# A change to a kernel

A Trainium2 kernel in Tile for eight cores. Each change is traced through the code before it is run; then its result is given, and at the end why.

## The inputs

From the reference program:

~~~python
kernel_name = 'mk_macaron_d1_jaxref_r8_d9d753'
~~~

The reference program's inputs, by name, type and shape, before any split over the cores:

~~~text
L0_attn_x: bfloat16 [32, 256, 128]
L0_attn_Wq: bfloat16 [128, 128]
L0_attn_Wk: bfloat16 [128, 128]
L0_attn_Wv: bfloat16 [128, 128]
L0_attn_Wo: bfloat16 [128, 128]
L0_attn_bo: bfloat16 [128]
L0_ffn_ln1_g: bfloat16 [128]
L0_ffn_ln1_b: bfloat16 [128]
L0_ffn_Wqkv: bfloat16 [128, 384]
L0_ffn_Wproj: bfloat16 [128, 128]
L0_ffn_ln2_g: bfloat16 [128]
L0_ffn_ln2_b: bfloat16 [128]
L0_ffn_Wgate: bfloat16 [128, 8]
L0_ffn_W1: bfloat16 [8, 128, 512]
L0_ffn_b1: bfloat16 [8, 512]
L0_ffn_W2: bfloat16 [8, 512, 128]
L0_ffn_b2: bfloat16 [8, 128]
~~~

## The kernel

This version passes the check below. Parts that the changes do not touch are left out, as marked.

~~~python
import math
import ml_dtypes
import numpy as np
import concourse.bass as bass
from concourse import mybir
from concourse.kernels.custom_comms.mesh import tile_mesh_allgather_device
dt = mybir.dt
AF = mybir.ActivationFunctionType
ALU = mybir.AluOpType
AX = mybir.AxisListType
F32, F16, BF16 = dt.float32, dt.float16, dt.bfloat16
GROUP = [list(range(8))]
EPS = 1e-5
CAPACITY = 2048.0
def input_shard_spec():
    return {}
def _f32_consts():
    p = np.arange(128)
    f = (p % 64) // 8 % 4
    inv = (1.0 / 10000.0 ** (np.arange(0, 8, 2, dtype=np.float32) / np.float32(8.0))).astype(np.float32)
    ang = np.arange(256, dtype=np.float32)[None, :] * inv[f][:, None]
    cos, sin = np.cos(ang), np.sin(ang)
    sc = np.float32(1.0 / math.sqrt(8.0))
    expw = np.tile(8.0 - np.arange(8, dtype=np.float32), (128, 1))
    return np.concatenate([cos * sc, sin * sc, cos, sin, expw], axis=1).astype(np.float32)
def _bf16_consts():
    p = np.arange(128)
    ident = np.eye(128)
    tri = (p[:, None] <= p[None, :]).astype(np.float64)
    ones = np.ones((128, 128))
    return np.concatenate([ident, tri, ones], axis=1).astype(ml_dtypes.bfloat16)
BIG = 60000.0
def _f16_consts():
    sel = np.zeros((128, 4, 2, 64))
    for hp in range(2):
        sel[48 + hp, :, hp, :] = 1.0
    r = np.arange(64)
    sel[64:, :, :] = BIG * np.eye(64)[:, None, None, :]
    tq = np.zeros((128, 64))
    tk = np.zeros((128, 64))
    tq[64:] = -BIG * (r[None, :] < r[:, None])
    tk[64:] = -BIG * (r[None, :] > r[:, None])
    return np.concatenate([sel.reshape(128, 512), tq, tk], axis=1).astype(np.float16)
# ... lines 44 to 46 left out
    def __init__(self, prio, gen, t, last):
        self.prio, self.gen, self.t, self.last, self.req = prio, gen, t, last, None
class Order:
    HOP, TABLE, BIAS = 0.2, 1.3, 0.15
    def __init__(self, tokens):
        self.free = {"pe": 0.0, "act": 0.0, "dve": 0.0, "pool": 0.0, "sp": 0.0}
        self.tokens = {k: [(0.0, f"{k}{i}") for i in range(n)] for k, n in tokens.items()}
        self.procs, self.cur, self.table = [], None, None
    def spawn(self, prio, gen):
        c = self.cur
        p = Proc(prio, gen, c.t if c else 0.0, c.last if c else None)
        self.procs.append(p)
        self.step(p, None)
    def step(self, p, value):
        keep, self.cur = self.cur, p
        try:
            p.req = p.gen.send(value)
        except StopIteration:
            self.procs.remove(p)
        self.cur = keep
    def delay(self, d):
        self.cur.t += d
    def fire(self, ev):
        ev.t = self.cur.t
    def put(self, token):
        self.tokens[token.rstrip("0123456789")].append((self.cur.t, token))
    def run(self):
        while self.procs:
            moved = True
            while moved:
                moved = False
                for p in list(self.procs):
                    if isinstance(p.req, Event) and p.req.t is not None:
                        p.t = max(p.t, p.req.t)
                        p.req = None
                        self.step(p, None)
                        moved = True
            best = None
            for p in self.procs:
                if p.req is None or isinstance(p.req, Event):
                    continue
                fastest = None
                for opt in p.req if isinstance(p.req, list) else (p.req,):
                    eng, d, tok, table = (opt + (None, None))[:4]
                    start = max(p.t + (0.0 if p.last == eng else self.HOP), self.free[eng])
                    if tok:
                        if not self.tokens[tok]:
                            continue
                        start = max(start, min(self.tokens[tok])[0] + self.HOP)
                    end = start + d + (self.BIAS if eng == "dve" else 0.0)
                    if fastest is None or end < fastest[0]:
                        fastest = (end, start, eng, d, tok, table)
                if fastest and (best is None or (fastest[1], p.prio) < best[0]):
                    best = ((fastest[1], p.prio), p) + fastest[2:]
            if best is None:
                assert not self.procs, [(p.prio, p.gen.__name__) for p in self.procs]
                return
            (start, _), p, eng, d, tok, table = best
            if table and table != self.table:
                self.table = table
                d += self.TABLE
            got = eng
            if tok:
                got = min(self.tokens[tok])
                self.tokens[tok].remove(got)
                got = got[1]
            p.t = self.free[eng] = start + d
            p.last = eng
            self.step(p, got)
def kernel(tc, ins, outs):
    nc = tc.nc
    V, S, G, T = nc.vector, nc.scalar, nc.gpsimd, nc.tensor
    out = outs[0]
    PS = bass.MemoryType.PSUM
    cf_d = nc.inline_tensor(_f32_consts(), name="cf32")
    cb_d = nc.inline_tensor(_bf16_consts(), name="cbf16")
    rk_d = nc.inline_tensor(
        np.repeat((np.arange(8)[None, :] < np.arange(8)[:, None]).astype(np.float32), 8, axis=1), name="rkmask"
    )
    ch_d = nc.inline_tensor(_f16_consts(), name="cf16")
    with (
        tc.manual_schedule(engines={mybir.EngineType.PE, mybir.EngineType.Activation, mybir.EngineType.DVE, mybir.EngineType.Pool}),
        tc.tile_pool(name="const", bufs=1) as cp,
        tc.tile_pool(name="state", bufs=1) as sp,
        tc.tile_pool(name="work", bufs=1) as wp,
        tc.tile_pool(name="small", bufs=3) as mp,
        tc.tile_pool(name="psum", bufs=1, space=PS) as psp,
    ):
        cb = cp.tile([128, 128 * 3], BF16, name="cb")
        nc.scalar.dma_start(out=cb[:], in_=cb_d[:, :])
        xin = [cp.tile([128, 4, 128], BF16, name=f"xin{j}") for j in range(2)]
        pid = nc.sync.partition_id()
        def load_x(j):
            xd = ins["L0_attn_x"][bass.ds(pid * 2 + 16 * j, 2), :, :].rearrange("b (q p) d -> p (b q) d", p=128)
            nc.sync.dma_start(out=xin[j][:], in_=xd)
        load_x(0)
        rows = cp.tile([36, 128], BF16, name="rows")
        for i, k in enumerate(["L0_ffn_ln1_g", "L0_ffn_ln1_b", "L0_ffn_ln2_g", "L0_ffn_ln2_b"]):
            nc.sync.dma_start(out=rows[32 + i : 33 + i, :], in_=ins[k][:].rearrange("(o d) -> o d", o=1))
        nc.sync.dma_start(out=rows[0:32, :], in_=ins["L0_ffn_b1"][:, :].rearrange("e (c f) -> (e c) f", f=128))
        wqkv = cp.tile([128, 384], BF16, name="wqkv")
        nc.scalar.dma_start(out=wqkv[:], in_=ins["L0_ffn_Wqkv"][:, :])
        ch = cp.tile([128, 640], F16, name="ch")
        nc.scalar.dma_start(out=ch[:], in_=ch_d[:, :])
        cf = cp.tile([128, 1024 + 8], F32, name="cf")
        nc.scalar.dma_start(out=cf[:], in_=cf_d[:, :])
        load_x(1)
        wproj = cp.tile([128, 128], BF16, name="wproj")
        nc.sync.dma_start(out=wproj[:], in_=ins["L0_ffn_Wproj"][:, :])
        wg = cp.tile([128, 8], BF16, name="wg")
        nc.sync.dma_start(out=wg[:], in_=ins["L0_ffn_Wgate"][:, :])
        bo = cp.tile([1, 128], BF16, name="bo")
        wa = cp.tile([128, 4, 128], BF16, name="wa")
        b2 = cp.tile([32, 4, 128], BF16, name="b2")
        rkm = cp.tile([128, 64], F32, name="rkm")
        w1 = cp.tile([128, 8, 512], BF16, name="w1")
        w2 = cp.tile([128, 8, 4, 128], BF16, name="w2")
        def load_rest():
            for e in range(0, 8, 2):
                yield ("sp", 1.0)
                nc.sync.dma_start(
                    out=w1[:, e : e + 2, :], in_=ins["L0_ffn_W1"][e : e + 2, :, :].rearrange("e d f -> d e f")
# ... lines 169 to 174 left out
            G.memset(b2[:], 0.0)
            yield ("sp", 3.0)
            for t in range(4):
                nc.sync.dma_start(out=b2[8 * t : 8 * t + 8, t, :], in_=ins["L0_ffn_b2"][:, :])
            nc.sync.dma_start(out=rkm[:], in_=rk_d[bass.ds(pid, 1), :].to_broadcast([128, 64]))
            yield ("sp", 2.5)
            for i, k in enumerate(["L0_attn_Wq", "L0_attn_Wk", "L0_attn_Wv", "L0_attn_Wo"]):
                nc.sync.dma_start(out=wa[:, i, :], in_=ins[k][:, :])
            nc.sync.dma_start(out=bo[:], in_=ins["L0_attn_bo"][:].rearrange("(o d) -> o d", o=1))
            O.delay(2.0)
            yield ("pool", 1.5)
            for j in range(2):
# ... lines 187 to 196 left out
        qd = [cp.tile([128, 2, 8, 256], F16, name=f"qd{j}") for j in range(3)]
        kz = [cp.tile([128, 8, 4, 2, 64], F16, name=f"kz{j}") for j in range(3)]
        kd = [cp.tile([128, 2, 8, 256], F16, name=f"kd{j}") for j in range(3)]
        qz = [cp.tile([128, 8, 4, 2, 64], F16, name=f"qz{j}") for j in range(3)]
        zsel = ch[:, 0:512].rearrange("p (o c) -> p o c", o=1).to_broadcast([128, 8, 512])
        def clear_copy(d):
            G.memset(d[:, 1, :, :].rearrange("p a t -> p (a t)").bitcast(F32), 0.0)
        def set_mask(eng, d, c0):
            m = ch[:, c0 : c0 + 64].rearrange("p (o c) -> p o c", o=1).to_broadcast([128, 32, 64])
            eng(d[:, 0, :, :].rearrange("p a (b t) -> p (a b) t", t=64), m)
        def set_select(eng, d):
            eng(d[:].rearrange("p a b h t -> p (a b h t)").rearrange("p (u c) -> p u c", c=512), zsel)
        nhalf = cp.tile([128, 8], F32, name="nhalf")
        V.memset(nhalf[:], -0.5)
        euler = cp.tile([128, 32], F32, name="euler")
        V.memset(euler[:], math.e)
        for d in (kd[0], kd[1]):
            clear_copy(d)
        id16 = cp.tile([128, 128], F16, name="id16")
        V.tensor_copy(id16[:], idb)
        id32 = cp.tile([128, 128], F32, name="id32")
        V.tensor_copy(id32[:], idb)
        scr = [nc.dram_tensor(f"scr{i}", [2, 2, 3, 8, 8, 256], F16) for i in range(12)]
        mscr = [nc.dram_tensor(f"mscr{i}", [2, 8, 4, 64], F16) for i in range(12)]
        vz = [cp.tile([128, 2, 4, 8, 18], F16, name=f"vz{j}") for j in range(2)]
        prob = [cp.tile([128, 6 * 512], F16, name=f"prob{i}") for i in range(2)]
        cols = cp.tile([128, 36], F32, name="cols")
        b1c = cols[:, 0:32].rearrange("p (e c) -> p e c", e=8)
        g1c, be1c, g2c, be2c = (cols[:, 32 + i : 33 + i] for i in range(4))
        perm = lambda a: a.rearrange("p (h i c) -> p h i c", h=2, i=8)
        wqr = cp.tile([128, 4, 128], BF16, name="wqr")
        wvf = cp.tile([128, 128], BF16, name="wvf")
        wap = cp.tile([128, 2, 128], BF16, name="wap")
        wv5 = wqkv[:].rearrange("p (c h s i) -> p s h i c", h=2, s=3, i=8)
        O = Order({"m": 2, "st": 3, "mx": 2, "po": 1, "front": 2, "ln": 2, "wv": 2})
        table = lambda n: [Event() for _ in range(n)]
        ready_m, ready_s, ready_v, ready_w = table(3), table(3), Event(), Event()
        fed, sent_hi, sent, loaded, filled, max_done, maxed, score_done = (table(12) for _ in range(8))
        valued = table(12)
        def bank(tok, shape, dtype=F32):
            return psp.tile(shape, dtype, tag=tok, name=tok)
        def prepare():
            O.delay(3.5)
            yield ("dve", 0.6)
            set_mask(V.tensor_copy, kd[0], 576)
            O.delay(2.0)
            tok = yield ("pe", 0.2, "m")
            prow = bank(tok, [128, 36], BF16)
            T.transpose(prow[:], rows[:], idb[0:36, 0:36])
            yield ("dve", 0.1)
            V.tensor_copy(cols[:], prow[:])
            prow = None
            O.put(tok)
            for j in (1, 0):
                yield ("dve", 0.9)
                r = perm(wqr[:, 2 * j + 1, :])
                for hp in range(2):
                    V.tensor_copy(perm(wqr[:, 2 * j, :])[:, hp, :, :], wv5[:, j, hp, :, :])
                    V.tensor_scalar(
# ... lines 256 to 281 left out
            set_mask(V.tensor_copy, qd[0], 512)
            yield ("act", 3.5)
            set_select(S.copy, kz[0])
            O.fire(ready_s[0])
            yield ("pool", 2.4)
            clear_copy(qd[1])
            clear_copy(kd[2])
            yield ("dve", 0.6)
            set_mask(V.tensor_copy, qd[1], 512)
            yield ("act", 3.5)
            set_select(S.copy, kz[1])
            O.fire(ready_s[1])
            yield ("pool", 4.0)
            set_mask(G.tensor_copy, kd[2], 576)
            yield ("act", 3.5)
            set_select(S.copy, qz[2])
            O.fire(ready_m[2])
            yield ("pool", 6.0)
            clear_copy(qd[2])
            set_mask(G.tensor_copy, qd[2], 512)
            for t_ in prob:
                G.memset(t_[:, 2048:3072].bitcast(F32), 0.0)
            yield ("act", 3.5)
            set_select(S.copy, kz[2])
            O.fire(ready_s[2])
        x = [sp.tile([128, 4, 128], F32, name=f"x{j}") for j in range(2)]
        xn = [sp.tile([128, 4, 128], F32, name=f"xn{j}") for j in range(2)]
        h2 = [sp.tile([128, 512], F16, name=f"h2_{j}") for j in range(2)]
        h2lo = [sp.tile([128, 512], F16, name=f"h2lo_{j}") for j in range(2)]
        saved = sp.tile([128, 8, 4, 128], F16, name="saved")
        def stats(src, double, k):
            yield ("dve", 0.4)
            st = wp.tile([128, 2, 6], F32, tag="bst" + k, name="bst")
            mv = wp.tile([128, 2, 2], F32, tag="mv" + k, name="mv")
            ve = wp.tile([128, 2, 2], F32, tag="ve" + k, name="ve")
            r = wp.tile([128, 2, 2], F32, tag="r" + k, name="r")
            for t in range(2):
                V.bn_stats(st[:, t, :], src[:, t, :])
            O.delay(0.1)
            yield ("dve", 0.15)
            for t in range(2):
                V.bn_aggr(mv[:, t, :], st[:, t, :])
            O.delay(0.1)
            yield ("dve", 0.15)
            V.tensor_scalar(out=ve[:, 0, :], in0=mv[:, :, 1], scalar1=EPS, scalar2=None, op0=ALU.add)
            if double:
                V.tensor_scalar(
                    out=ve[:, 1, :], in0=mv[:, :, 1], scalar1=1.0 + EPS, scalar2=EPS * EPS, op0=ALU.mult, op1=ALU.add
                )
            n = 2 if double else 1
            yield ("pool", 0.98 if double else 0.66)
            G.tensor_tensor(
                out=r[:, 0:n, :], in0=ve[:, 0:n, :], in1=nhalf[:, 0 : 2 * n].rearrange("p (a t) -> p a t", t=2), op=ALU.pow
            )
            return mv, r, ve[:, 1, :]
        def normalize(dst, src, mv, r, vec, k):
            yield ("dve", 0.1)
            nm = wp.tile([128, 2], F32, tag="nmr" + k, name="nmr")
            V.scalar_tensor_tensor(out=nm[:], in0=mv[:, :, 0], scalar=-1.0, in1=r, op0=ALU.mult, op1=ALU.mult)
            vec = (yield [("act", 0.78), ("dve", 0.6)]) == "dve"
            for t in range(2):
                if vec:
# ... lines 344 to 349 left out
        def turned(src, d32, gcol, bcol, vec):
            tok = yield ("pe", 0.3, "m")
            p = bank(tok, [128, 256])
            for t in range(2):
                T.transpose(p[:, 128 * t : 128 * t + 128], src[:, t, :], id32[:])
            vec = (yield [("act", 0.47), ("dve", 0.45)]) == "dve"
            if vec:
                if gcol is not None:
                    V.tensor_scalar(out=d32[:], in0=p[:], scalar1=gcol, scalar2=bcol, op0=ALU.mult, op1=ALU.add)
                else:
                    V.tensor_copy(d32[:], p[:])
            elif gcol is not None:
                S.activation(d32[:], p[:], AF.Identity, bias=bcol, scale=gcol)
            else:
                S.copy(d32[:], p[:])
            p = None
            O.put(tok)
        copy_on = {"dve": V.tensor_copy, "act": S.copy, "pool": G.tensor_copy}
        def split(hi, lo, d32, vec):
            copy_on[(yield [("dve", 0.2), ("act", 0.28)])](hi, d32[:])
            (V if (yield [("dve", 0.35), ("pool", 0.65)]) == "dve" else G).tensor_tensor(out=lo, in0=d32[:], in1=hi, op=ALU.subtract)
        SC = 1.0 / math.sqrt(8.0)
        GATHER = 8.0
        flat = lambda a: a.rearrange("p (o f) -> p o f", o=1)
        def front(A, b, vec):
# ... lines 375 to 378 left out
            src = A["src"][j][:, 2 * bb : 2 * bb + 2, :]
            k = yield ("dve", 0.0, "front")
            W = lambda shape, dtype, tag: wp.tile(shape, dtype, tag=tag + k, name=tag)
            mv, r, w_ = yield from stats(src, rope, k)
            xh = xn[j][:, 2 * bb : 2 * bb + 2, :] if rope else W([128, 2, 128], F32, "xh")
            yield from normalize(xh, src, mv, r[:, 1 if rope else 0, :], vec, k)
            if rope:
                A["scale"][b] = mp.tile([128, 2], F32, tag=f"scale{b}", name="scale")
# ... lines 387 to 391 left out
            yield from turned(xh, d32, g1c if rope else None, be1c, vec)
            h16, hlo = W([128, 256], F16, "h16"), W([128, 256], F16, "hlo")
            yield from split(h16[:], hlo[:], d32, vec)
            hl = W([128, 2, 3, 256], F16, "hl")
            sd = scr[idx]
            def send(w, a, b_):
                for hp in range(2):
                    yield ("sp", 0.5)
                    nc.sync.dma_start(
                        out=sd[w, hp, a:b_, :, :, :].rearrange("s i c t -> (i c) s t"),
                        in_=hl[64 * hp : 64 * hp + 64, w, a:b_, :],
                    )
            def lower(w, hi32, f):
                lo = hl[:, w, 1 if w else 2, :]
                if f is not None:
                    yield ("dve", 0.34)
                    V.scalar_tensor_tensor(out=lo, in0=hi32[0][:, w, :], scalar=f, in1=hl[:, w, 0, :], op0=ALU.mult, op1=ALU.subtract)
                else:
                    e_ = V if (yield [("dve", 0.35), ("pool", 0.65)]) == "dve" else G
                    e_.tensor_tensor(out=lo, in0=hi32, in1=hl[:, w, 0, :], op=ALU.subtract)
                copy_on[(yield [("dve", 0.13), ("pool", 0.35), ("act", 0.28)])](hl[:, w, 2 if w else 1, :], hl[:, w, 0, :])
# ... lines 413 to 437 left out
            else:
# ... lines 439 to 444 left out
                for w in (1, 0):
                    f = 1.0 if w else SC
                    if (yield [("dve", 0.33), ("act", 0.28)]) == "dve":
                        V.tensor_scalar(out=hl[:, w, 0, :], in0=p[:, w, :], scalar1=f, scalar2=None, op0=ALU.mult)
                    else:
# ... lines 450 to 452 left out
                def rest(tok):
                    for w in (1, 0):
                        yield from lower(w, held, 1.0 if w else SC)
                        if w == 0:
                            held.clear()
                            O.put(tok)
                        yield gate[w]
                        yield from send(w, 1, 3)
                        O.fire(gate[2 + w])
                O.spawn(O.cur.prio, rest(tok))
                for w in (1, 0):
                    yield from send(w, 0, 1)
# ... lines 465 to 468 left out
            if idx < 4:
                yield ready_v
            tok = yield ("pe", 0.15, "m")
            pv = bank(tok, [128, 2, 128])
            for t in range(2):
# ... lines 474 to 476 left out
            for hp in range(2):
                for kp in range(2):
                    copy_on[(yield [("dve", 0.2), ("act", 0.16)])](
                        vz[j][64 * hp : 64 * hp + 64, bb, kp::2, :, 9 * hp : 9 * hp + 8],
                        pv[64 * kp : 64 * kp + 64, :, :].rearrange("p k (c h i) -> p k c h i", h=2, i=8)[:, :, :, hp, :],
                    )
            pv = None
            O.put(tok)
            O.fire(valued[idx])
            for w in (1, 0):
                yield gate[2 + w]
            O.fire(sent[idx])
            O.put(k)
        def loads(idx):
            yield sent_hi[idx]
# ... lines 492 to 494 left out
            yield ready_m[n]
            O.delay(1.6)
            for hp in range(2):
                yield ("sp", 0.4)
                nc.sync.dma_start(
                    out=kd[n][8 * hp : 8 * hp + 8, :, :, :].rearrange("p c a t -> p c (a t)"),
                    in_=flat(sd[1, hp, 0, :, :, :].rearrange("i c t -> i (c t)")).to_broadcast([8, 2, 2048]),
                )
                yield ("sp", 0.55)
                nc.sync.dma_start(
                    out=qz[n][8 * hp : 8 * hp + 8, :, :, hp, :],
                    in_=sd[0, hp, 0, :, :, :].rearrange("i c (b t) -> i c b t", b=4),
                )
            O.delay(2.0)
            O.fire(loaded[idx])
        def loads_s(idx):
            yield sent[idx]
            yield loaded[idx]
            if idx >= 3:
                yield score_done[idx - 3]
            n, sd = idx % 3, scr[idx]
            yield ready_s[n]
            O.delay(1.6)
            yield ("sp", 0.4)
            nc.sync.dma_start(
                out=qd[n][0:48, :, :, :].rearrange("p c a t -> p c (a t)"),
                in_=flat(sd[0, :, :, :, :, :].rearrange("h s i c t -> (h s i) (c t)")).to_broadcast([48, 2, 2048]),
            )
            for hp in range(2):
                yield ("sp", 0.55)
                nc.sync.dma_start(
                    out=kz[n][24 * hp : 24 * hp + 24, :, :, hp, :],
                    in_=sd[1, hp, :, :, :, :].rearrange("s i c (b t) -> (s i) c b t", b=4),
                )
            O.delay(2.2)
            O.fire(filled[idx])
        def maxima():
            for idx in range(12):
                yield loaded[idx]
                raw = mp.tile([128, 2, 5, 8], F32, tag="raw", name="raw")
                box = []
                for n in range(10):
                    tok = yield ("pe", 0.27, "mx")
                    O.cur.prio = 10 * idx
                    O.spawn(10 * idx, reduce_bank(tok, idx, n, max_bank(tok, idx, n), raw, box))
                O.fire(max_done[idx])
        def max_bank(tok, idx, n):
            m_ = idx % 3
            gg, p = divmod(n, 5)
            mx = bank(tok, [128, 512])
            jobs = [(p, 3, 0), (p, 2, 256), (p, 0, 448)] if p < 4 else [(c, 1, 128 * c) for c in range(4)]
            for x_, (c, i, o) in enumerate(jobs):
                c += 4 * gg
                lw = qz[m_][:, c, i, :, :].rearrange("p h t -> p (h t)")
                if i:
                    T.matmul(
                        mx[:, o : o + 64 * i], lw, kd[m_][:, 1, c, 0 : 64 * i], start=x_ == 0, stop=False
                    )
                t0 = 64 * i
                T.matmul(
                    mx[:, o + 64 * i : o + 64 * i + 64], lw, kd[m_][:, 0, c, t0 : t0 + 64],
                    start=False, stop=x_ == len(jobs) - 1,
                )
            return mx
        def reduce_bank(tok, idx, n, mx, raw, box):
            gg, p = divmod(n, 5)
            yield ("dve", 0.6)
            V.tensor_reduce(
                out=raw[:, gg, p, :], in_=mx[:].rearrange("p (s k) -> p s k", k=64), axis=AX.X, op=ALU.max, negate=True
            )
            mx = None
            O.put(tok)
            box.append(n)
            if len(box) < 10:
                return
            O.delay(0.1)
            yield ("dve", 0.4)
            nm = mp.tile([128, 2, 4, 4], F16, tag="nm", name="nm")
            V.tensor_copy(nm[:, :, :, 0], raw[:, :, 0:4, 7])
            V.tensor_reduce(out=nm[:, :, :, 3], in_=raw[:, :, 0:4, 0:4], axis=AX.X, op=ALU.min)
            V.tensor_reduce(out=nm[:, :, :, 2], in_=raw[:, :, 0:4, 4:7], axis=AX.X, op=ALU.min)
            V.tensor_reduce(
                out=nm[:, :, :, 1], in_=raw[:, :, 4, :].rearrange("p g (c s) -> p g c s", s=2), axis=AX.X, op=ALU.min
            )
            ms = mscr[idx]
            tok = yield ("pe", 0.1, "m")
            pn = bank(tok, [32, 128], F16)
            T.transpose(pn[:], nm[:].rearrange("p g c i -> p (g c i)"), id16[:])
            e_ = yield [("act", 0.16), ("dve", 0.13)]
            nmT = wp.tile([32, 128], F16, tag=f"nmT{idx % 6}", name="nmT")
            copy_on[e_](nmT[:], pn[:])
            pn = None
            O.put(tok)
            if idx >= 3:
                yield score_done[idx - 3]
            yield ready_s[idx % 3]
            yield ("pool", 0.55)
            G.dma_start(
                out=ms[:, :, :, :].rearrange("h c i q -> (c i) h q"), in_=nmT[:].rearrange("p (h q) -> p h q", h=2)
            )
            O.delay(1.7)
            yield ("pool", 0.55)
            G.dma_start(
                out=qd[idx % 3][48:50, :, :, :].rearrange("p c a t -> p c (a t)"),
                in_=flat(ms[:, :, :, :].rearrange("h c i q -> h (c i q)")).to_broadcast([2, 2, 2048]),
            )
            O.delay(2.6)
            O.fire(maxed[idx])
        def score_bank(tok, idx, gg, p):
            m_ = idx % 3
            st = bank(tok, [128, 512])
            if p < 4:
                jobs = [(p, 0, 0, 1, 0), (p, 0, 1, 3, 64), (p, 1, 2, 2, 256), (p, 2, 2, 1, 384), (p, 2, 3, 1, 448)]
            else:
                jobs = [(c, kb, kb, 1, 128 * c + 32 * (kb - 1)) for c in range(4) for kb in (1, 3)]
            for x_, (c, kb, qb, n, o) in enumerate(jobs):
                c += 4 * gg
                t0 = 64 * qb
                T.matmul(
                    st[:, o : o + 64 * n], kz[m_][:, c, kb, :, :].rearrange("p h t -> p (h t)"),
                    qd[m_][:, 0 if kb == qb else 1, c, t0 : t0 + 64 * n], start=x_ == 0, stop=x_ == len(jobs) - 1,
                )
            return st
        def exp_bank(tok, st, p, pr, box, done):
            yield ("act", 0.48, None, "exp")
            if p < 4:
                S.activation(pr[:, 512 * p : 512 * p + 512], st[:], AF.Exp)
            else:
                zp = pr[:, 2048:3072].rearrange("p (s z q) -> p s z q", z=2, q=64)
                S.activation(zp[:, :, 1, :], st[:].rearrange("p (s q) -> p s q", q=64), AF.Exp)
            st = None
            O.put(tok)
            box.append(p)
            if len(box) == 5:
                O.fire(done)
        def pv_pair(b, gg, p, pr, po):
            j, bb = divmod(b, 2)
            c = 4 * gg + p
            o, z = 512 * p, 2048 + 256 * p
            first = c == 0
            for qt, kb, o_ in (
                (0, 0, o), (0, 1, z), (1, 0, o + 128), (1, 1, o + 256), (1, 2, o + 384), (1, 3, z + 128),
            ):
                T.matmul(
                    po[:, qt, c, :], pr[:, o_ : o_ + 128], vz[j][:, bb, kb, c, :], start=first, stop=c == 7 and kb == 3,
                )
                first = False
        used = [[Event(), Event()]]
        def scores(A):
            expd = [[Event(), Event()] for _ in range(4)]
            weighed = table(8)
            O.spawn(O.cur.prio, weigh(A, expd, weighed))
            before = A["before"]
            if before is not None:
                yield before
            for b in range(4):
# ... lines 651 to 684 left out
        def weigh_end(A, b, tok, po):
# ... lines 686 to 688 left out
            rl = wp.tile([128, 2, 16, 1], F32, tag="rl" + k, name="rl")
# ... lines 690 to 692 left out
            on = wp.tile([128, 2, 16, 8], F16, tag="on" + k, name="on")
# ... lines 694 to 701 left out
            oT = wp.tile([128, 256], F16, tag="oT" + k, name="oT")
# ... lines 703 to 717 left out
        def tl(tag, dtype=F32):
            return mp.tile([128, 4, 8], dtype, tag=tag, name=tag)
        bc = lambda a: a.rearrange("p (t o) -> p t o", o=1).to_broadcast([128, 4, 8])
        ew = expw.rearrange("p (o e) -> p o e", o=1).to_broadcast([128, 4, 8])
        def onehot(src, mxv, tag):
# ... lines 723 to 730 left out
            wm = mp.tile([128, 4], F32, tag=tag + "m", name=tag + "m")
# ... lines 732 to 738 left out
        def route(j, box, tok, mkb, ge, exp_ok):
# ... lines 740 to 746 left out
            mx1 = mp.tile([128, 4], F32, tag="mx1", name="mx1")
# ... lines 748 to 754 left out
            def power():
                if exp_ok():
                    yield ("act", 0.12)
                    S.activation(ee[:], ex[:], AF.Exp)
                else:
                    yield ("pool", 5.5)
                    G.tensor_tensor(out=ee[:], in0=euler[:].rearrange("p (t e) -> p t e", t=4), in1=ex[:], op=ALU.pow)
                O.fire(powered)
# ... lines 763 to 769 left out
            mx2 = mp.tile([128, 4], F32, tag="mx2", name="mx2")
# ... lines 771 to 774 left out
            mkb[j] = mp.tile([128, 4, 8], BF16, tag=f"mkb{j}", name="mkb")
            V.tensor_tensor(out=mkb[j][:], in0=oh1[:], in1=oh2[:], op=ALU.add)
            def gates():
                yield powered
                yield ("dve", 0.1)
                sm = mp.tile([128, 4], F32, tag="sm", name="sm")
# ... lines 781 to 783 left out
                rs_ = mp.tile([128, 4], F32, tag="rs_", name="rs_")
# ... lines 785 to 787 left out
                g_ = mp.tile([128, 4, 8], F32, tag=f"ge{j}", name="ge")
# ... lines 789 to 796 left out
        def ffn(ly, finish, src):
            A = {
# ... lines 799 to 802 left out
            turned_ = table(4)
            def emit(b, box, tok):
                j, bb = divmod(b, 2)
                xs = xn[j][:, 2 * bb : 2 * bb + 2, :]
# ... lines 807 to 813 left out
                box.clear()
                O.put(tok)
                O.spawn(O.cur.prio, after(b, j, bb, xs, cs))
            def after(b, j, bb, xs, cs):
                vec = b == 3
                k = yield ("dve", 0.0, "ln")
                mv, r, _ = yield from stats(xs, False, k)
                xh = wp.tile([128, 2, 128], F32, tag="xh" + k, name="xh")
                yield from normalize(xh, xs, mv, r[:, 0, :], vec, k)
                d32 = wp.tile([128, 256], F32, tag="d32" + k, name="d32")
                yield from turned(xh, d32, g2c, be2c, vec)
                yield from split(h2[j][:, cs], h2lo[j][:, cs], d32, vec)
                O.put(k)
                O.fire(turned_[b])
                if bb == 0:
                    return
                yield turned_[b - 1]
                tok = yield ("pe", 0.15, "m")
                pg = bank(tok, [128, 4, 8])
                for t in range(4):
                    ts_ = slice(128 * t, 128 * t + 128)
                    T.matmul(pg[:, t, :], h2[j][:, ts_], wg[:], start=t == 0, stop=False)
                for t in range(4):
                    ts_ = slice(128 * t, 128 * t + 128)
                    T.matmul(pg[:, t, :], h2lo[j][:, ts_], wg[:], start=False, stop=t == 3)
                O.spawn(O.cur.prio, settle(j))
                box, pg = [pg], None
                yield from route(j, box, tok, mkb, ge, lambda: not A["gelu"])
                O.fire(masked[j])
            A["emit"], masked = emit, table(2)
            def settle(j):
                yield masked[j]
                tok = yield ("pe", 0.1, "m")
                tot = bank(tok, [128, 8])
                for t in range(4):
                    T.matmul(tot[:], oneb, mkb[j][:, t, :], start=t == 0, stop=t == 3)
                yield ("dve", 0.1)
                mine = mp.tile([128, 8], F32, tag="mine", name="mine")
                V.tensor_copy(mine[:], tot[:])
                tot = None
                O.put(tok)
                every = mp.tile([128, 8, 8], F32, tag=f"every{j}", name="every")
                tile_mesh_allgather_device(tc, every[:], mine[:], "R p f -> S p R f", replica_groups=GROUP)
                t_gather = O.cur.t + GATHER
                tok = yield ("pe", 0.1, "m")
                pc = bank(tok, [128, 4, 8])
                T.matmul(pc[:], trib, mkb[j][:], start=True, stop=False)
                for d in range(1, 4):
                    T.matmul(pc[:, d:4, :], oneb, mkb[j][:, 0 : 4 - d, :], start=False, stop=d == 3)
                yield ("dve", 0.1)
                cn = mp.tile([128, 4, 8], F32, tag=f"cn{j}", name="cn")
                V.tensor_copy(cn[:], pc[:])
                pc = None
                O.put(tok)
                O.cur.t = max(O.cur.t, t_gather)
                yield ge["done"][j]
                if j == 0:
                    yield ("dve", 0.25)
                    A["room"] = mp.tile([128, 8], F32, tag="room", name="room")
                    V.tensor_reduce(out=A["room"][:], in_=every[:].rearrange("p r e -> p e r"), axis=AX.X, op=ALU.add)
                    V.tensor_scalar(
                        out=A["room"][:], in0=A["room"][:], scalar1=-1.0, scalar2=CAPACITY, op0=ALU.mult, op1=ALU.add
                    )
                yield ("dve", 0.14)
                wev = mp.tile([128, 8, 8], F32, tag="wev", name="wev")
                V.tensor_tensor(out=wev[:], in0=every[:], in1=rkm[:].rearrange("p (r e) -> p r e", r=8), op=ALU.mult)
                O.delay(0.12)
                yield ("dve", 0.14)
                off = mp.tile([128, 8], F32, tag="off", name="off")
                V.tensor_reduce(out=off[:], in_=wev[:].rearrange("p r e -> p e r"), axis=AX.X, op=ALU.add)
                O.delay(0.12)
                yield ("dve", 0.08)
                lim = mp.tile([128, 1, 8], F32, tag="lim", name="lim")
                if j == 0:
                    V.tensor_scalar(out=lim[:, 0, :], in0=off[:], scalar1=-1.0, scalar2=CAPACITY, op0=ALU.mult, op1=ALU.add)
                else:
                    V.tensor_tensor(out=lim[:, 0, :], in0=A["room"][:], in1=off[:], op=ALU.subtract)
                O.delay(0.12)
                yield ("dve", 0.1)
                keep = tl("keep")
                V.tensor_tensor(out=keep[:], in0=cn[:], in1=lim[:].to_broadcast([128, 4, 8]), op=ALU.is_le)
                O.delay(0.12)
                yield ("dve", 0.1)
                gk = mp.tile([128, 4, 8], F32, tag=f"gk{j}", name="gk")
                V.tensor_tensor(out=gk[:], in0=ge[j][:], in1=keep[:], op=ALU.mult)
                kept[j] = gk
                aside, A["aside"][j] = A["aside"][j], []
                def put_in():
                    for e in aside:
                        yield ("dve", 1.05)
                        combine(j, e, saved[:, e, :, :])
                    O.fire(A["emptied"][j])
                O.spawn(O.cur.prio + 1, put_in())
                tok = yield ("pe", 0.13, "m")
                pgt = bank(tok, [32, 128])
                T.transpose(pgt[:], gk[:].rearrange("p t e -> p (t e)"), id32[:])
                yield ("dve", 0.2)
                geT = mp.tile([32, 128], F16, tag=f"geT{j}", name="geT")
                V.tensor_copy(geT[:], pgt[:])
                pgt = None
                O.put(tok)
                tok = yield ("pe", 0.3, "m")
                pb2 = bank(tok, [128, 4, 128])
                T.matmul(pb2[:], geT[:], b2[:], start=True, stop=True)
                yield ("dve", 0.6)
                V.tensor_tensor(out=xn[j][:], in0=xn[j][:], in1=pb2[:], op=ALU.add)
                pb2 = None
                O.put(tok)
                one_less(j)
            def combine(j, e, y):
                for t in range(4):
                    V.scalar_tensor_tensor(
                        out=xn[j][:, t, :], in0=y[:, t, :], scalar=kept[j][:, t, e : e + 1], in1=xn[j][:, t, :],
                        op0=ALU.mult, op1=ALU.add,
                    )
                one_less(j)
            left = [9, 9]
            def one_less(j):
                left[j] -= 1
                if left[j] == 0:
                    finish(j)
            A["aside"], A["emptied"], A["gelu"] = [[], []], table(2), False
            def moe():
                units = [(j, e) for j in range(2) for e in range(8)]
                gelued, read = table(16), table(16)
                def prio(j):
                    return 40 * ly + 35 + 50 * j
                def second():
                    for i, (j, e) in enumerate(units):
                        O.cur.prio = prio(j)
                        yield gelued[i]
                        hm = prob[i % 2][:, 0:2048].rearrange("p (c t) -> p c t", c=4)
                        if j:
                            yield A["emptied"][0]
                        tok = None
                        for c in range(4):
                            if tok is None:
                                tok = yield ("pe", 0.27, "mx")
                                pe = bank(tok, [128, 4, 128])
                            else:
                                yield ("pe", 0.27)
                            for f in range(4):
                                T.matmul(
                                    pe[:, c, :], hm[:, f, 128 * c : 128 * c + 128], w2[:, e, f, :],
                                    start=c == 0 and f == 0, stop=c == 3 and f == 3,
                                )
                        O.fire(read[i])
                        O.spawn(prio(j), gather(j, e, pe, tok))
                        pe = None
                    O.fire(A["done"])
                def gather(j, e, pe, tok):
                    yield ("dve", 1.05 if j in kept else 0.6)
                    if j in kept:
                        combine(j, e, pe)
                    else:
                        V.tensor_copy(saved[:, e, :, :], pe[:])
                        A["aside"][j].append(e)
                    pe = None
                    O.put(tok)
                def gelu(tok, ph, hm, c, e, i, box):
                    yield ("act", 0.59, None, "gelu")
                    S.activation(hm[:, c, :], ph[:], AF.Gelu, bias=b1c[:, e, c : c + 1])
                    ph = None
                    O.put(tok)
                    box.append(c)
                    if len(box) == 4:
                        O.fire(gelued[i])
                yield A["scored"]
                A["gelu"] = True
                O.spawn(prio(0), second())
                for i, (j, e) in enumerate(units):
                    O.cur.prio = prio(j)
                    yield A["weighed"][6 + i] if i < 2 else read[i - 2]
                    yield turned_[2 * j]
                    yield turned_[2 * j + 1]
                    hm = prob[i % 2][:, 0:2048].rearrange("p (c t) -> p c t", c=4)
                    box = []
                    for c in range(4):
                        tok = yield ("pe", 0.27, "st")
                        ph = bank(tok, [128, 512])
                        T.matmul(ph[:], w1[:, e, 128 * c : 128 * c + 128], h2[j][:], start=True, stop=True)
                        O.spawn(prio(j), gelu(tok, ph, hm, c, e, i, box))
                        ph = None
            A["moe"] = moe
            return A
        def finish_first(j):
            V.scalar_tensor_tensor(out=x[j][:], in0=xn[j][:], scalar=0.5, in1=xin[j][:], op0=ALU.mult, op1=ALU.add)
            for bb in range(2):
                O.fire(fed[4 + 2 * j + bb])
        def emit_mid(b, box, tok):
            j, bb = divmod(b, 2)
            xs = x[j][:, 2 * bb : 2 * bb + 2, :]
            yield ("dve", 0.34)
            V.tensor_tensor(out=xs, in0=xs, in1=box[0][:], op=ALU.add)
            box.clear()
            O.put(tok)
            O.fire(fed[8 + b])
        od = out[:, :, :].rearrange("(j b) (q p) d -> p j (b q) d", j=2, p=128)
        def finish_last(j):
            xo = sp.tile([128, 512], BF16, name=f"xo{j}")
# ... lines 1014 to 1018 left out
            tile_mesh_allgather_device(tc, gat, xo[:], "R p f -> S p R f", replica_groups=GROUP)
            for n, q in enumerate((nc.sync, nc.gpsimd, nc.sync, nc.gpsimd)):
                q.dma_start(
                    out=od[:, j, 8 * n : 8 * n + 8, :],
                    in_=gat[:, 2 * n : 2 * n + 2, :].rearrange("p r (t d) -> p (r t) d", t=4),
                )
        def seq(A):
            yield from scores(A)
# ... lines 1027 to 1032 left out
        for b in range(4):
            fed[b].t = 6.5
        O.spawn(5, prepare())
        O.spawn(90, load_rest())
        for A in (A1, A2, A3):
            for b in range(4):
                idx = 4 * A["ly"] + b
                O.spawn(10 * idx + 3, front(A, b, idx < 2 or 4 <= idx < 8))
                O.spawn(10 * idx, loads(idx))
                O.spawn(10 * idx + 1, loads_s(idx))
        O.spawn(0, maxima())
        for A in (A1, A2, A3):
            O.spawn(1, seq(A))
        for A in (A1, A3):
            O.spawn(35, A["moe"]())
        O.run()
~~~

## The check

Each version is built for the chip and then run in the instruction-level simulator with its race detector on. The run must end, and the outputs must be finite and agree with the reference within bounds. A version can fail by a data race, a semaphore race, a deadlock, NaN or inf, wrong values, a read of memory that it has not written, or a refusal by the build. The simulator fills memory that was never written with NaN and refuses most reads of bytes that still belong to an earlier tile. Tile gives a tile its slot at its first write; tiles of one tag take their slots in the order in which the code first writes them, while other ready work may be reordered; a deadlock over slots is found when the kernel is built. The race detector takes semaphore waits and drains, with what follows from them, as order. Queue order serves between TensorE's matmuls and transposes, except in the row-tile case below; on another engine it does not order a compute instruction's write after an earlier compute instruction's read, whatever the distance. It also counts as data races, when nothing orders them, two engines on one PSUM bank and 32-partition quadrant, reads included; two matmuls from different row tiles of one tiling mode into one bank and quadrant; and two Pool instructions in which different Q7 cores both read or both write the same 16 partitions, the cores being counted from each operand's start partition. A wait on an engine's compute instruction covers its earlier compute instructions. Most reads of SBUF or PSUM bytes last written under another tensor's name are refused, padding included.

## Change 1, to the kernel above

~~~diff
--- before.py
+++ after.py
@@ -129,7 +129,7 @@
         tc.tile_pool(name="const", bufs=1) as cp,
         tc.tile_pool(name="state", bufs=1) as sp,
         tc.tile_pool(name="work", bufs=1) as wp,
-        tc.tile_pool(name="small", bufs=3) as mp,
+        tc.tile_pool(name="small", bufs=2) as mp,
         tc.tile_pool(name="psum", bufs=1, space=PS) as psp,
     ):
         cb = cp.tile([128, 128 * 3], BF16, name="cb")
@@ -228,7 +228,7 @@
         wvf = cp.tile([128, 128], BF16, name="wvf")
         wap = cp.tile([128, 2, 128], BF16, name="wap")
         wv5 = wqkv[:].rearrange("p (c h s i) -> p s h i c", h=2, s=3, i=8)
-        O = Order({"m": 2, "st": 3, "mx": 2, "po": 1, "front": 2, "ln": 2, "wv": 2})
+        O = Order({"m": 2, "st": 3, "mx": 2, "po": 1, "front": 2, "ln": 2, "wv": 2, "cp": 1})
         table = lambda n: [Event() for _ in range(n)]
         ready_m, ready_s, ready_v, ready_w = table(3), table(3), Event(), Event()
         fed, sent_hi, sent, loaded, filled, max_done, maxed, score_done = (table(12) for _ in range(8))
@@ -308,7 +308,7 @@
         xn = [sp.tile([128, 4, 128], F32, name=f"xn{j}") for j in range(2)]
         h2 = [sp.tile([128, 512], F16, name=f"h2_{j}") for j in range(2)]
         h2lo = [sp.tile([128, 512], F16, name=f"h2lo_{j}") for j in range(2)]
-        saved = sp.tile([128, 8, 4, 128], F16, name="saved")
+        saved = sp.tile([128, 4, 4, 128], F16, name="saved")
         def stats(src, double, k):
             yield ("dve", 0.4)
             st = wp.tile([128, 2, 6], F32, tag="bst" + k, name="bst")
@@ -528,15 +528,20 @@
                 )
             O.delay(2.2)
             O.fire(filled[idx])
+        VIA_ACT = tuple(range(12))
         def maxima():
             for idx in range(12):
                 yield loaded[idx]
                 raw = mp.tile([128, 2, 5, 8], F32, tag="raw", name="raw")
+                copied = None
+                if idx in VIA_ACT:
+                    yield ("pe", 0.0, "cp")
+                    copied = wp.tile([128, 5, 512], F16, tag="copied", name="copied")
                 box = []
-                for n in range(10):
+                for n in (0, 5, 1, 6, 2, 7, 3, 8, 4, 9):
                     tok = yield ("pe", 0.27, "mx")
                     O.cur.prio = 10 * idx
-                    O.spawn(10 * idx, reduce_bank(tok, idx, n, max_bank(tok, idx, n), raw, box))
+                    O.spawn(10 * idx, reduce_bank(tok, idx, n, max_bank(tok, idx, n), raw, copied, box))
                 O.fire(max_done[idx])
         def max_bank(tok, idx, n):
             m_ = idx % 3
@@ -556,16 +561,36 @@
                     start=False, stop=x_ == len(jobs) - 1,
                 )
             return mx
-        def reduce_bank(tok, idx, n, mx, raw, box):
+        def reduce_bank(tok, idx, n, mx, raw, copied, box):
             gg, p = divmod(n, 5)
-            yield ("dve", 0.6)
-            V.tensor_reduce(
-                out=raw[:, gg, p, :], in_=mx[:].rearrange("p (s k) -> p s k", k=64), axis=AX.X, op=ALU.max, negate=True
-            )
+            if copied is not None and gg == 0:
+                yield ("act", 0.48)
+                S.copy(copied[:, p, :], mx[:])
+            else:
+                yield ("dve", 0.6)
+                V.tensor_reduce(
+                    out=raw[:, gg, p, :], in_=mx[:].rearrange("p (s k) -> p s k", k=64), axis=AX.X, op=ALU.max, negate=True
+                )
             mx = None
             O.put(tok)
             box.append(n)
-            if len(box) < 10:
+            if copied is not None and p == 4 and gg == 0:
+                c = copied[:].rearrange("p b (s k) -> p (b s) k", k=64)
+                for k, d in ((32, 0.75), (16, 0.4), (8, 0.25)):
+                    O.delay(0.1)
+                    yield ("dve", d)
+                    V.tensor_tensor(out=c[:, :, 0:k], in0=c[:, :, 0:k], in1=c[:, :, k : 2 * k], op=ALU.max)
+                O.delay(0.1)
+                yield ("dve", 0.4)
+                V.tensor_reduce(
+                    out=raw[:, 0, :, :].rearrange("p b s -> p (b s)"), in_=c[:, :, 0:8], axis=AX.X, op=ALU.max, negate=True
+                )
+                copied = c = None
+                O.put("cp0")
+                box.append("tree")
+                if len(box) < 11:
+                    return
+            elif len(box) < (11 if idx in VIA_ACT else 10):
                 return
             O.delay(0.1)
             yield ("dve", 0.4)
@@ -899,9 +924,9 @@
                 kept[j] = gk
                 aside, A["aside"][j] = A["aside"][j], []
                 def put_in():
-                    for e in aside:
+                    for s_, e in enumerate(aside):
                         yield ("dve", 1.05)
-                        combine(j, e, saved[:, e, :, :])
+                        combine(j, e, saved[:, s_, :, :])
                     O.fire(A["emptied"][j])
                 O.spawn(O.cur.prio + 1, put_in())
                 tok = yield ("pe", 0.13, "m")
@@ -966,7 +991,7 @@
                     if j in kept:
                         combine(j, e, pe)
                     else:
-                        V.tensor_copy(saved[:, e, :, :], pe[:])
+                        V.tensor_copy(saved[:, len(A["aside"][j]), :, :], pe[:])
                         A["aside"][j].append(e)
                     pe = None
                     O.put(tok)
~~~

### Trace

1. Hunks in order.
 - Pool `small`: `bufs=3` becomes 2, so every `mp` tag has two slots.
 - `Order` gains the token `"cp": 1`.
 - `saved` shrinks from `[128, 8, 4, 128]` to `[128, 4, 4, 128]` F16.
 - `maxima` takes the "cp" token, makes `copied` (`wp`, one slot, `[128, 5, 512]` F16), and visits banks in the order 0, 5, 1, 6, 2, 7, 3, 8, 4, 9.
 - `reduce_bank`: banks with gg=0 go by `S.copy` into `copied`. After bank 4, three `tensor_tensor` max steps and one `tensor_reduce` fill `raw[:, 0]`. The box count becomes 11.
 - `put_in` and `gather` index `saved` by position in the aside list.

2. Space. `saved` goes from 8192 to 4096 bytes per partition, and `copied` adds 5·512·2 = 5120. The growth of 1024 is offset by one dropped slot per `mp` tag: `raw` 320, `every0`, `every1` and `wev` 256 each already give 1088. The total therefore shrinks.

3. Does every `mp` tag survive with two slots? `gk{j}`, `ge{j}`, `mkb{j}`, `every{j}`, `cn{j}`, `geT{j}` and `room` are made once per ffn layer, and there are two such layers. `mine`, `wev`, `off`, `lim` and `keep` are made four times, and their reads follow within `settle`. The bodies of `route`, `onehot` and `gates` are partly left out. A layer has two routes, so at most two tiles per tag are seen to overlap in the printed lines.

4. `raw` with two slots. The first write for idx+2 needs the cp token from idx+1's tree, since `O.put("cp0")` follows that tree's reduce. The `nm` reads of idx run at priority 10·idx and wait only for box 11. At equal DVE start the lower priority number wins, so they are emitted long before idx+2's writes. `nm` is read by the transpose soon after, also at the lower priority number. No cycle shows.

5. Could the tree be emitted before all five copies? The ACT order for one idx is banks 0, 1, 2, 3, 4. With two "mx" tokens, bank 3 may still be pending when bank 4 is spawned. Both have priority 10·idx, bank 3 has the earlier ready time, and the strict `<` leaves a tie with the earlier entry of `procs`. The copies are thus emitted in bank order. `copied` is one Tile tile, so the ACT-to-DVE semaphores come from its access history.

6. Box count: ten bank entries and "tree" make 11. If bank 9's reduce is last, its `elif len(box) < 11` falls through. If the tree is last, its own test falls through. Exactly one generator goes on to `nm`, and only after both halves of `raw` have been written.

7. Slot of `copied`. The next idx takes "cp0" only after the last read is emitted. `maxima` sets `copied = None`, and so does the tree. A gg=1 generator may keep its argument for a while. The slot release depends on the tile's accessors, none of which lies in that branch. The next tile's first write follows all the reads.

8. Coverage of `copied`. For p<4, the jobs write 0:192 with 192:256, then 256:384 with 384:448, then 448:512. For p=4, each c writes 128c to 128c+128. All 512 columns are written, and five banks fill the tile. `c` is `[128, 40, 64]`; the steps use 0:32 with 32:64, 0:16 with 16:32, 0:8 with 8:16, then reduce 0:8. The output `raw[:, 0]` is 5·8 = 40 columns in the same (b, s) order. The in-place output coincides exactly with in0. Shapes close.

9. Engines and banks. `S.copy` reads PSUM and writes F16 to SBUF, which is legal. The bank token returns after the copy is emitted, and Tile orders the next matmul behind that read. By the Trainium skill two engines must not touch one bank and quadrant at once; here one bank has one reader, ordered on both sides.

10. `saved` slots. `gather` writes slot `len(A["aside"][j])` and then appends e, so position matches the enumeration in `put_in`. Units of j=1 wait for `yield A["emptied"][0]`, so slots are reused only after j=0's reads are emitted. Could a fifth entry occur? A unit costs four gelus at 0.59, about 2.4, while the gather costs 8. Settling of j=0 can start after `turned_[1]`, ahead of `A["scored"]`. Parts of `scores`, `route` and `weigh` are left out, so the count cannot be formed; four looks sufficient.

11. Values that enter `copied`. Can every PSUM value be held in F16? The selector is `sel[64:] = BIG * np.eye(64)` and the key mask is `tk[64:] = -BIG * (r[None, :] > r[:, None])`, with `BIG = 60000.0`. `qz` carries the selector and `kd[.][:, 0]` the mask. The diagonal matmul in `max_bank` reads `kd[m_][:, 0, c, t0 : t0 + 64]`. For query q and key k>q, row 64+q contributes 60000·(−60000) = −3.6e9.

12. In the kernel before the change this is harmless: PSUM and `raw` are F32 and only the negated maximum leaves. Now `S.copy(copied[:, p, :], mx[:])` casts the whole bank to F16, whose largest finite magnitude is 65504. An ordinary cast gives −inf. The Trainium skill does not say that the output cast saturates. Every gg=0 bank contains diagonal blocks: idx 0, bank 0 has columns 192:256, 384:448 and 448:512, with 63 masked keys in the row for q=0.

13. Does the infinity reach an output? In the tree max(−inf, finite) is finite, and key 0 is visible to every query, so position 0 of each segment stays finite. Row q=0 keeps −inf at positions 1 to 7 after the last `tensor_tensor`, and the final reduce over 0:8 removes them. `raw` is finite, and its rounding to F16 equals what `nm` already did. The final numbers would agree with the reference, as a shared shift in softmax cancels.

14. The infinity is nevertheless written by the copies and written again by the `tensor_tensor` steps on the diagonal segments, for all twelve idx. A check that objects to infinities on the way stops at the first gg=0 copy. If only outputs are looked at, nothing is left to catch.

15. Weighing. Ordering, slots, shapes and box counts close in the printed lines. The unseen aside count is a small risk. The one certain event is the overflow of −3.6e9 in an F16 tile, met at idx 0, bank 0. The forecast is an infinity on the way, with real doubt whether an intermediate −inf that vanishes in the maximum is held against the version.

Verdict before the run: it produces NaN or inf (chance of passing: 42 in 100).

### Result

The version produced NaN or inf.

~~~text
concourse.bass_interp.WorkerFailure: Worker process crashed during simulation: 1 (exit code 1), 2 (exit code 1), 3 (exit code 1), 4 (exit code 1), 5 (exit code 1), 6 (exit code 1), 7 (exit code 1), 8 (exit code 1)
Worker 1 raised bass_rust.NonfiniteError: copied_359 has 15872 nonfinite elements, 9.6875%
(The other workers' errors are in this exception's `raised`, and on stderr.)
~~~

## Trying a fix

Steps 11, 12 and 14 found it. The message's 15872 is 16 diagonal blocks times 2 heads times 496, the masked positions in columns 0:32; 9.6875% is of 163840, the first tree step's 128·40·32 elements. A repair must keep mask products within F16.

~~~diff
--- before.py
+++ after.py
@@ -30,5 +30,5 @@
     ones = np.ones((128, 128))
     return np.concatenate([ident, tri, ones], axis=1).astype(ml_dtypes.bfloat16)
-BIG = 60000.0
+BIG = 240.0
 def _f16_consts():
     sel = np.zeros((128, 4, 2, 64))
~~~

A masked product becomes -57600, so the F16 copy stays finite unless the raw score lies below about -7900. The maximum is rounded to F16 exactly as before, whereas a BF16 tile would coarsen it. In the scores exp(-57600 plus an ordinary score) is still zero. The layout and the order of events stay as they are. What remains is a race in left-out parts that the stop hid. Chance of passing: 84 in 100.

The patched version passed the check.

The run confirms that smaller masks clear the nonfinite values and that no race hid behind them; the patched version was not run on a chip. The patch cures the fault for the check. It gives up headroom: masks now rest on scores far below 57600, in `score_bank` too. "must keep mask products within F16" is false: `copied` in BF16 or F32 is another place to mend.

## Why change 1 failed

The deciding rule is F16's range against the constants in the code; the objection to nonfinite intermediates comes from the message. Before the change the DVE reduced F32 PSUM directly, and only maxima left the bank. By the code's arithmetic the −inf would vanish in the maximum, and in this run it was the checker that objected.

On a chip. Only the checker objects to this; by the code and the pages no harm to the result on a chip follows (not run).

The trace in hindsight. The forecast was right, for the right cause: steps 11 and 12 decided it.

Step 14 is false in "stops at the first gg=0 copy": the percentage points to the first `tensor_tensor` over all five banks, where one copy writes 128·512 = 65536 elements. First operand and result have the same count of infinities, so which was inspected is open.

The failing run settles the doubts of steps 12 to 15: the cast does not saturate in the simulator, and an −inf that later disappears is held against the version. The patched version passed with the same `saved` and pool sizes, so on the simulator the unseen aside count of step 10 and the left-out parts in step 3 did no harm. Step 10's "four looks sufficient" was a guess, as was the emission order in step 4.

To carry over. When a change copies a whole masked score bank into a narrower dtype instead of reducing it first, multiply out the mask constants and compare them with that dtype's largest finite value, even if a later maximum discards them.
